# A change to a kernel

A Trainium2 kernel in Tile. Each change is traced through the code before it is run; then its result is given, and at the end why.

## The inputs

From the reference program:

~~~python
kernel_name = 'mk_adaln_d2_jaxref_r8_933ce2'
~~~

The reference program's inputs, by name, type and shape:

~~~text
L0_attn_hidden_states: float32 [1, 1024, 256]
L0_attn_q_a_w: float32 [192, 256]
L0_attn_q_a_ln_w: float32 [192]
L0_attn_q_b_w: float32 [3072, 192]
L0_attn_kv_a_w: float32 [1088, 256]
L0_attn_kv_a_ln_w: float32 [64]
L0_attn_kv_b_w: float32 [4096, 64]
L0_attn_o_w: float32 [256, 2048]
L0_attn_sp_q_w: float32 [256, 256]
L0_attn_sp_k_w: float32 [256, 256]
L0_attn_sp_v_w: float32 [256, 256]
L0_attn_sp_o_w: float32 [256, 256]
L0_attn_gate_w: float32 [2, 256]
L0_attn_gate_b: float32 [2]
L0_ffn_Wg: float32 [8, 256, 256]
L0_ffn_Wu: float32 [8, 256, 256]
L0_ffn_Wd: float32 [8, 256, 256]
L0_ffn_Wr: float32 [256, 8]
L0_ffn_temperature: float32 [1]
L0_c: float32 [1, 256]
L0_wmod: float32 [256, 1536]
L1_attn_Wq: float32 [256, 256]
L1_attn_bq: float32 [256]
L1_attn_Wk: float32 [256, 256]
L1_attn_bk: float32 [256]
L1_attn_Wv: float32 [256, 256]
L1_attn_bv: float32 [256]
L1_attn_Wo: float32 [256, 256]
L1_attn_bo: float32 [256]
L1_ffn_shared_w1: float32 [2, 256, 176]
L1_ffn_shared_b1: float32 [2, 176]
L1_ffn_shared_w2: float32 [2, 176, 256]
L1_ffn_shared_b2: float32 [2, 256]
L1_ffn_routed_w1: float32 [16, 256, 176]
L1_ffn_routed_b1: float32 [16, 176]
L1_ffn_routed_w2: float32 [16, 176, 256]
L1_ffn_routed_b2: float32 [16, 256]
L1_ffn_centroids: float32 [16, 256]
L1_ffn_bias: float32 [16]
L1_c: float32 [1, 256]
L1_wmod: float32 [256, 1536]
~~~

## The kernel

This version passes the check below. Parts that the changes do not touch are left out, as marked.

~~~python
from contextlib import ExitStack
import concourse.bass as bass
import concourse.tile as tile
from concourse import mybir
from concourse.masks import make_causal_mask, make_identity
from concourse._compat import with_exitstack
F32 = mybir.dt.float32
AF = mybir.ActivationFunctionType
ALU = mybir.AluOpType
AX = mybir.AxisListType
P = 128
T = 1024
NT = T // P
HID = 256
NH = 16
DN, DR, DV = 128, 64, 128
QR, KVR = 192, 64
PW = 32
NG = NH * PW // P
LN_EPS, RMS_EPS = 1e-5, 1e-6
NE0 = 8
NE1, TOPK1 = 16, 4
FF1 = 176
ZONE_LO, ZONE_HI, ZONE_C = 0.5 - 0.2876820724517809, 0.5, 0.36787944117144233
MASKED = -1e30
@with_exitstack
def adaln_two_layers(ctx: ExitStack, tc: tile.TileContext, a: dict, out: bass.AP):
    nc = tc.nc
    pool = lambda name, bufs=1, **kw: tc.tile_pool(name=name, bufs=bufs, **kw)
    base = ctx.enter_context(pool("base"))
    small = ctx.enter_context(pool("small", 4))
    tmp = ctx.enter_context(pool("tmp", 3))
    ew = ctx.enter_context(pool("ew", 3))
    psum = ctx.enter_context(pool("psum", 2, space=bass.MemoryType.PSUM))
    sc_tile = lambda: psum.tile([P, T], F32, tag="sc", name="sc")
    mm_tile = lambda: psum.tile([P, 512], F32, tag="mm", name="mm")
    av_tile = lambda: psum.tile([P, 512], F32, tag="av", name="av")
    turn = [0]
    def evacuate(dst, src):
        turn[0] ^= 1
        if turn[0]:
            nc.scalar.copy(dst, src)
        else:
            nc.vector.tensor_copy(dst, src)
    x = base.tile([P, NT, HID], F32, name="x")
    xv = a["x"].rearrange("o (t p) d -> p (o t) d", p=P)
    for i in range(2):
        nc.sync.dma_start(x[:, 4 * i : 4 * i + 4, :], xv[:, 4 * i : 4 * i + 4, :])
    cT = base.tile([P, 4], F32, name="cT")
    nc.sync.dma_start(cT[:, 0:2], a["c0"].rearrange("o (k p) -> p (o k)", p=P))
    nc.sync.dma_start(cT[:, 2:4], a["c1"].rearrange("o (k p) -> p (o k)", p=P))
    ident = base.tile([P, P], F32, name="ident")
    make_identity(nc, ident)
    cmask = base.tile([P, P], F32, name="cmask")
    make_causal_mask(nc, cmask, MASKED)
    ranks_first = {}
    for n in (NE0, NE1):
        low = base.tile([P, n, n], F32, tag=f"low{n}", name=f"low{n}")
        nc.gpsimd.memset(low, 1.0)
        nc.gpsimd.affine_select(
            out=low, in_=low, compare_op=ALU.is_ge, fill=0.0, base=-1,
            pattern=[[1, n], [-1, n]], channel_multiplier=0,
        )
        ranks_first[n] = low
    cs = base.tile([P, 4], F32, name="cs")
    nc.scalar.activation(cs, cT, AF.Silu)
    modT, gates_bc, shift_bc = [], [], None
    with pool("wmod", 2) as wmp:
        for l in range(2):
            wm = wmp.tile([P, 2, 6 * HID], F32, name="wm")
            nc.sync.dma_start(wm, a[f"wmod{l}"].rearrange("(k p) m -> p k m", p=P))
            crep = wmp.tile([P, 2, P], F32, name="crep")
            nc.vector.tensor_copy(crep, cs[:, 2 * l : 2 * l + 2].unsqueeze(2).to_broadcast([P, 2, P]))
            pm = mm_tile()
            for i in range(12):
                for k in range(2):
# ... lines 77 to 80 left out
            mt = base.tile([P, 12], F32, tag=f"modT{l}", name=f"modT{l}")
# ... lines 82 to 92 left out
            g = wmp.tile([P, 512], F32, name="g")
            nc.vector.tensor_copy(g, pg)
            sign = wmp.tile([P, 512], F32, name="sign")
            nc.vector.tensor_scalar(sign, g, 0.0, 2.0, ALU.is_ge, ALU.mult)
            nc.vector.tensor_scalar_add(sign, sign, -1.0)
            mag = wmp.tile([P, 512], F32, name="mag")
            nc.vector.scalar_tensor_tensor(mag, g, -1.0, g, ALU.mult, ALU.max)
            gb = base.tile([P, 512], F32, tag=f"gbc{l}", name=f"gbc{l}")
            nc.vector.scalar_tensor_tensor(gb, mag, 0.25, sign, ALU.max, ALU.mult)
            gates_bc.append(gb)
            if l == 1:
# ... lines 104 to 108 left out
                shift_bc = base.tile([P, 512], F32, name="shift_bc")
                nc.vector.tensor_copy(shift_bc[:, :HID], pb[:, :HID])
                nc.vector.tensor_scalar_add(shift_bc[:, HID:], pb[:, HID:], 1.0)
    hT = base.tile([P, 2, T], F32, name="hT")
    def layernorm(l, which, keep=None):
        mt = modT[l]
        s0 = 6 * which
        for i in range(2):
            st = small.tile([P, 4, 6], F32, name="st")
            mv = small.tile([P, 4, 2], F32, name="mv")
            for t in range(4):
                nc.vector.bn_stats(st[:, t, :], x[:, 4 * i + t, :])
                nc.vector.bn_aggr(mv[:, t, :], st[:, t, :])
            rs = small.tile([P, 4], F32, name="rs")
            nc.vector.tensor_scalar_add(rs, mv[:, :, 1], LN_EPS)
            sd = small.tile([P, 4], F32, name="sd")
            nc.scalar.activation(sd, rs, AF.Sqrt)
            rstd = small.tile([P, 4], F32, name="rstd")
            nc.vector.reciprocal(rstd, sd)
            pts = [mm_tile() for _ in range(2)]
            for t in range(4):
                tt = 4 * i + t
                n = tmp.tile([P, HID], F32, name="n") if keep is None else keep[:, tt, :]
                nc.vector.tensor_scalar(
                    n, x[:, tt, :], mv[:, t, 0:1], rstd[:, t : t + 1], ALU.subtract, ALU.mult
                )
                if keep is not None:
                    nc.vector.tensor_mul(n, n, shift_bc[:, HID:])
                    nc.vector.tensor_add(n, n, shift_bc[:, :HID])
                for k in range(2):
                    nc.tensor.transpose(pts[k][:, t * P : (t + 1) * P], n[:, k * P : (k + 1) * P], ident)
            for k in range(2):
                dst = hT[:, k, i * 512 : (i + 1) * 512]
                if keep is None:
                    nc.scalar.activation(
                        dst, pts[k], AF.Identity,
                        bias=mt[:, s0 + k : s0 + k + 1], scale=mt[:, s0 + 2 + k : s0 + 3 + k],
                    )
                else:
                    evacuate(dst, pts[k])
    def softmax_transposed(pp, sc, nk, pt, qi):
        nmax = small.tile([P, 1], F32, name="nmax")
        nc.vector.tensor_reduce(nmax, sc[:, :nk], AX.X, ALU.max, negate=True)
        pr = pp.tile([P, T], F32, name="pr")
        ssum = small.tile([P, 1], F32, name="ssum")
        nc.scalar.activation(pr[:, :nk], sc[:, :nk], AF.Exp, bias=nmax, accum_out=ssum)
        rsum = small.tile([P, 1], F32, name="rsum")
        nc.vector.reciprocal(rsum, ssum)
        nc.vector.tensor_scalar_mul(pr[:, :nk], pr[:, :nk], rsum)
        for k0 in range(0, nk // P, 4):
            n = min(4, nk // P - k0)
            ptp = mm_tile()
            for i in range(n):
                nc.tensor.transpose(
                    ptp[:, i * P : (i + 1) * P], pr[:, (k0 + i) * P : (k0 + i + 1) * P], ident
                )
            evacuate(
                pt[:, k0 : k0 + n, qi * P : (qi + 1) * P],
                ptp[:, : n * P].rearrange("p (k q) -> p k q", q=P),
            )
    def small_projections(wp, qkv, ws, scale_q):
        wt = []
        for name in ws:
            w = wp.tile([P, 2, 512], F32, tag=name, name=name)
            nc.sync.dma_start(w, a[name].rearrange("(k p) m -> p k m", p=P))
            wt.append(w)
        qT = qkv.tile([P, NG, T], F32, name="qT")
        kT = qkv.tile([P, NG, T], F32, name="kT")
        v = qkv.tile([P, NT, 512], F32, name="v")
        for dst, w, put in ((qT, wt[0], scale_q[0]), (kT, wt[1], scale_q[1])):
            for g in range(NG):
                for i in range(2):
                    ps = mm_tile()
                    for k in range(2):
                        nc.tensor.matmul(
                            ps, w[:, k, g * P : (g + 1) * P], hT[:, k, i * 512 : (i + 1) * 512],
                            start=(k == 0), stop=(k == 1),
                        )
                    put(dst[:, g, i * 512 : (i + 1) * 512], ps, g)
        for t in range(NT):
            ps = mm_tile()
            for k in range(2):
                nc.tensor.matmul(
                    ps, hT[:, k, t * P : (t + 1) * P], wt[2][:, k, :], start=(k == 0), stop=(k == 1)
                )
            evacuate(v[:, t, :], ps)
        return qT, kT, v
    def small_attention(pp, ptp, qT, kT, v, ctxT, kd, causal, bv=None):
        for g in range(NG):
            for qg in range(2):
                av = av_tile()
                for j in range(4):
                    rows = slice(PW * j, PW * j + kd)
                    pt = ptp.tile([P, NT, 512], F32, name="pt")
                    for qi in range(4):
                        qt = 4 * qg + qi
                        nk = (qt + 1) * P if causal else T
                        sc = sc_tile()
                        for c0 in range(0, nk, 512):
                            c1 = min(nk, c0 + 512)
                            nc.tensor.matmul(
                                sc[:, c0:c1], qT[rows, g, qt * P : (qt + 1) * P], kT[rows, g, c0:c1],
                                start=True, stop=True,
                            )
                        if causal:
                            diag = sc[:, qt * P : (qt + 1) * P]
                            nc.vector.tensor_add(diag, diag, cmask)
                        softmax_transposed(pp, sc, nk, pt, qi)
                    nkc = 4 * qg + 4 if causal else NT
                    h = 4 * g + j
                    for kc in range(nkc):
                        q0 = max(0, kc - 4 * qg) * P if causal else 0
                        nc.tensor.matmul(
                            av[PW * j : PW * (j + 1), q0:], v[:, kc, h * PW : (h + 1) * PW], pt[:, kc, q0:],
                            start=(kc == 0), stop=(kc == nkc - 1),
                        )
                dst = ctxT[:, g, qg * 512 : (qg + 1) * 512]
                if bv is None:
                    evacuate(dst, av)
                else:
                    nc.vector.tensor_scalar_add(dst, av, bv[:, g : g + 1])
    layernorm(0, 0)
    acc = base.tile([P, NT, HID], F32, name="acc")
    with pool("l0a") as l0, pool("pp", 2) as pp, pool("pt", 2) as ptpool:
        wA = l0.tile([P, 2, QR + KVR + 2], F32, name="wA")
        nc.sync.dma_start(wA, a["wA"].rearrange("(k p) m -> p k m", p=P))
        lnw = l0.tile([P, 2], F32, name="lnw")
        nc.sync.dma_start(lnw, a["lnw"].rearrange("(k p) -> p k", p=P))
        gate_b = l0.tile([P, 2], F32, name="gate_b")
        nc.sync.dma_start(gate_b, a["gate_b"].partition_broadcast(P))
        q0T = l0.tile([P, T], F32, name="q0T")
        mixT = l0.tile([P, T], F32, name="mixT")
        lg = l0.tile([P, NT, 2], F32, name="lg")
        gsm = l0.tile([P, NT, 2], F32, name="gsm")
        with pool("lowrank") as lr:
            qa = lr.tile([P, NT, QR + KVR], F32, name="qa")
            sq = lr.tile([P, NT, 2], F32, name="sq")
            junk = lr.tile([P, QR], F32, name="junk")
            for t in range(NT):
                ps = mm_tile()
                for k in range(2):
                    nc.tensor.matmul(
                        ps[:, : QR + KVR + 2], hT[:, k, t * P : (t + 1) * P], wA[:, k, :],
                        start=(k == 0), stop=(k == 1),
                    )
# ... lines 254 to 259 left out
            sd = lr.tile([P, NT, 2], F32, name="sdq")
            nc.scalar.activation(sd, sq, AF.Sqrt)
            rn = lr.tile([P, NT, 2], F32, name="rn")
            nc.vector.reciprocal(rn, sd)
            for i in range(2):
                pts = [mm_tile() for _ in range(2)]
                for j in range(4):
                    t = 4 * i + j
                    nc.vector.tensor_scalar_mul(qa[:, t, :QR], qa[:, t, :QR], rn[:, t, 0:1])
                    nc.vector.tensor_scalar_mul(qa[:, t, QR:], qa[:, t, QR:], rn[:, t, 1:2])
                    for k in range(2):
                        nc.tensor.transpose(
                            pts[k][:, j * P : (j + 1) * P], qa[:, t, k * P : (k + 1) * P], ident
                        )
                for k, dst in enumerate((q0T, mixT)):
                    nc.scalar.activation(
                        dst[:, i * 512 : (i + 1) * 512], pts[k], AF.Copy, scale=lnw[:, k : k + 1]
                    )
            gm = lr.tile([P, NT], F32, name="gm")
            nc.vector.tensor_reduce(gm, lg, AX.X, ALU.max)
            nc.vector.tensor_sub(lg, lg, gm.unsqueeze(2).to_broadcast([P, NT, 2]))
            nc.scalar.activation(gsm, lg, AF.Exp)
            gs = lr.tile([P, NT], F32, name="gs")
            nc.vector.tensor_reduce(gs, gsm, AX.X, ALU.add)
            nc.vector.reciprocal(gs, gs)
            nc.vector.tensor_mul(gsm, gsm, gs.unsqueeze(2).to_broadcast([P, NT, 2]))
        with pool("pat") as pat:
            wo = pat.tile([P, NG, HID], F32, name="wo")
            put_q = lambda dst, ps, g: nc.scalar.mul(dst, ps, 0.25)
            put_k = lambda dst, ps, g: nc.vector.tensor_copy(dst, ps)
            qT, kT, v = small_projections(pat, pat, ("sp_q", "sp_k", "sp_v"), (put_q, put_k))
            nc.sync.dma_start(wo, a["sp_o"].rearrange("(g p) m -> p g m", p=P))
            ctxT = pat.tile([P, NG, T], F32, name="ctxT")
            small_attention(pp, ptpool, qT, kT, v, ctxT, 16, False)
            for t in range(NT):
                ps = mm_tile()
                for g in range(NG):
                    nc.tensor.matmul(
                        ps[:, :HID], ctxT[:, g, t * P : (t + 1) * P], wo[:, g, :],
                        start=(g == 0), stop=(g == NG - 1),
                    )
                nc.vector.tensor_scalar_mul(acc[:, t, :], ps[:, :HID], gsm[:, t, 1:2])
        with pool("mla") as ml, pool("mla2", 2) as m2:
            cos = ml.tile([P, T], F32, name="cos")
            nc.sync.dma_start(cos, a["cos"])
            sin = ml.tile([P, T], F32, name="sin")
            nc.sync.dma_start(sin, a["sin"])
            scale = (DN + DR) ** -0.5
            def rope(dst, ps, i, mul):
                cols = slice(i * 512, (i + 1) * 512)
                t1 = m2.tile([P, 512], F32, name="t1")
                t2 = m2.tile([P, 512], F32, name="t2")
                nc.vector.scalar_tensor_tensor(t1, ps, mul, cos[:, cols], ALU.mult, ALU.mult)
                for s in range(4):
                    src, to = slice(32 * s, 32 * s + 32), slice(32 * (s ^ 1), 32 * (s ^ 1) + 32)
                    nc.vector.scalar_tensor_tensor(
                        t2[to, :], ps[src, :], mul, sin[src, cols], ALU.mult, ALU.mult
                    )
                nc.vector.tensor_add(dst[:, cols], t1, t2)
            for pr_i in range(NH // 2):
                wq = m2.tile([P, 384], F32, name="wq")
                nc.sync.dma_start(wq, a["q_b"][pr_i, 0:P, :])
                wmix = m2.tile([P, 512], F32, name="wmix")
                nc.sync.dma_start(wmix[0:64, 0:384], a["q_b"][pr_i, P:QR, :])
                nc.sync.dma_start(wmix[64:128, :], a["kv_b"][pr_i])
                wk = m2.tile([P, 2, P], F32, name="wk")
                nc.sync.dma_start(
                    wk, a["k_pe"][:, pr_i * P : (pr_i + 1) * P].rearrange("(k p) m -> p k m", p=P)
                )
                wo = m2.tile([P, 2, HID], F32, name="wo2")
# ... lines 330 to 332 left out
                qn = [m2.tile([P, T], F32, tag=f"qn{j}", name=f"qn{j}", bufs=1) for j in range(2)]
                kn = [m2.tile([P, T], F32, tag=f"kn{j}", name=f"kn{j}", bufs=1) for j in range(2)]
                qpe = m2.tile([P, T], F32, name="qpe")
                kpe = m2.tile([P, T], F32, name="kpe")
                vv = m2.tile([P, NT, 2 * DV], F32, name="vv")
# ... lines 338 to 364 left out
                for qg in range(2):
                    cx = m2.tile([P, 2, 512], F32, name="cx")
                    for j in range(2):
                        pe = slice(64 * j, 64 * j + 64)
                        pt = ptpool.tile([P, NT, 512], F32, name="pt")
# ... lines 370 to 386 left out
                    for qi in range(4):
# ... lines 388 to 396 left out
                        )
    def residual(gate):
        for t in range(NT):
            nc.vector.tensor_mul(acc[:, t, :], acc[:, t, :], gate)
            nc.vector.tensor_add(x[:, t, :], x[:, t, :], acc[:, t, :])
    residual(gates_bc[0][:, :HID])
    def by_expert(ap, n):
        return ap.unsqueeze(2).to_broadcast([P, NT, n])
    def top_mask(rt, s, n, k):
        sj = s.unsqueeze(2).to_broadcast([P, NT, n, n])
        se = s.unsqueeze(3).to_broadcast([P, NT, n, n])
        gt = rt.tile([P, NT, n, n], F32, name="gt")
        eq = rt.tile([P, NT, n, n], F32, name="eq")
# ... lines 410 to 413 left out
        mask = rt.tile([P, NT, n], F32, name="mask")
# ... lines 415 to 417 left out
    def normalize(rt, w, n):
        s = rt.tile([P, NT], F32, name="wsum_n")
        nc.vector.tensor_reduce(s, w, AX.X, ALU.add)
        nc.vector.tensor_scalar_max(s, s, 1e-8)
        nc.vector.reciprocal(s, s)
        nc.vector.tensor_mul(w, w, by_expert(s, n))
    def router_sigmoid(rt, w, n, neg):
        ps = mm_tile()
# ... lines 426 to 431 left out
        sg = rt.tile([P, NT, n], F32, name="sigm")
# ... lines 433 to 439 left out
    with pool("l0f") as rt, pool("l0f2", 2) as f2:
        wr = rt.tile([P, 2, NE0], F32, name="wr")
        nc.sync.dma_start(wr, a["wr"].rearrange("(k p) e -> p k e", p=P))
        tmpr = rt.tile([P, 1], F32, name="tmpr")
# ... lines 444 to 448 left out
        zone = rt.tile(shape, F32, name="zone")
        nc.vector.tensor_scalar(zone, inh, ZONE_LO, None, ALU.is_ge)
        nc.vector.scalar_tensor_tensor(zone, inh, ZONE_HI, zone, ALU.is_le, ALU.mult)
        dist = rt.tile(shape, F32, name="dist")
        nc.vector.tensor_scalar_add(dist, inh, -ZONE_C)
        nc.vector.scalar_tensor_tensor(dist, dist, -1.0, dist, ALU.mult, ALU.max)
        wts = rt.tile(shape, F32, name="wts")
        nc.scalar.activation(wts, dist, AF.Exp, scale=-1.0 / 0.1)
        fb = rt.tile(shape, F32, name="fb")
        nc.scalar.activation(fb, dist, AF.Exp, scale=-1.0 / 0.3)
        nc.vector.tensor_mul(wts, wts, zone)
        none = rt.tile([P, NT], F32, name="none")
        nc.vector.tensor_reduce(none, wts, AX.X, ALU.add)
        nc.vector.tensor_scalar(none, none, 1e-8, None, ALU.is_lt)
        some = rt.tile([P, NT], F32, name="some")
# ... lines 464 to 471 left out
        for e in range(NE0):
            w = ew.tile([P, 3, 2, HID], F32, tag="ew", name="w")
            for i, name in enumerate(("wg", "wu", "wd")):
                nc.sync.dma_start(w[:, i], a[name][e].rearrange("(k p) f -> p k f", p=P))
            he = f2.tile([P, 2, T], F32, name="he")
            for f in range(2):
                for i in range(2):
                    cols = slice(i * 512, (i + 1) * 512)
                    gu = sc_tile()
                    for s in range(2):
                        for k in range(2):
                            nc.tensor.matmul(
                                gu[:, s * 512 : (s + 1) * 512], w[:, s, k, f * P : (f + 1) * P], hT[:, k, cols],
                                start=(k == 0), stop=(k == 1),
                            )
                    sg = tmp.tile([P, 512], F32, name="sg")
                    nc.scalar.activation(sg, gu[:, :512], AF.Silu)
                    nc.vector.tensor_mul(he[:, f, cols], gu[:, 512:], sg)
            for t in range(NT):
                ps = mm_tile() if t % 2 else av_tile()
                for f in range(2):
                    nc.tensor.matmul(
# ... lines 494 to 496 left out
                if e == 0:
                    nc.vector.tensor_scalar_mul(acc[:, t, :], ps[:, :HID], wts[:, t, 0:1])
                else:
                    nc.vector.scalar_tensor_tensor(
                        acc[:, t, :], ps[:, :HID], wts[:, t, e : e + 1], acc[:, t, :], ALU.mult, ALU.add
                    )
    residual(gates_bc[0][:, HID:])
    layernorm(1, 0)
    with pool("l1a") as l1, pool("pp1", 2) as pp, pool("pt1", 2) as ptpool:
        bias = l1.tile([P, 3, NG], F32, name="bias")
        nc.sync.dma_start(bias, a["l1_bias"].rearrange("b (g p) -> p b g", p=P))
        def put_q(dst, ps, g):
            nc.vector.tensor_scalar(dst, ps, bias[:, 0, g : g + 1], 0.25, ALU.add, ALU.mult)
        def put_k(dst, ps, g):
            nc.scalar.activation(dst, ps, AF.Identity, bias=bias[:, 1, g : g + 1])
        qT, kT, v = small_projections(l1, l1, ("l1_q", "l1_k", "l1_v"), (put_q, put_k))
        wo = l1.tile([P, NG, HID], F32, name="wo")
        nc.sync.dma_start(wo, a["l1_o"].rearrange("(g p) m -> p g m", p=P))
        alibi = a["alibi"].rearrange("(g j) t -> j g t", j=4)
        for j in range(4):
            nc.sync.dma_start(kT[PW * j + 16 : PW * j + 17, :, :], alibi[j : j + 1])
        ctxT = l1.tile([P, NG, T], F32, name="ctxT")
        small_attention(pp, ptpool, qT, kT, v, ctxT, 17, True, bv=bias[:, 2, :])
        for t in range(NT):
            ps = mm_tile()
            for g in range(NG):
                nc.tensor.matmul(
                    ps[:, :HID], ctxT[:, g, t * P : (t + 1) * P], wo[:, g, :],
                    start=(g == 0), stop=(g == NG - 1),
                )
            at = tmp.tile([P, HID], F32, name="at")
            nc.vector.tensor_mul(at, ps[:, :HID], gates_bc[1][:, :HID])
            nc.vector.tensor_add(x[:, t, :], x[:, t, :], at)
    layernorm(1, 1, keep=acc)
    with pool("l1f") as rt, pool("l1f2", 2) as f2:
        wr = rt.tile([P, 2, NE1], F32, name="wr")
        nc.sync.dma_start(wr, a["centroids"].rearrange("(k p) e -> p k e", p=P))
        rb = rt.tile([P, NE1], F32, name="rb")
        nc.sync.dma_start(rb, a["route_bias"].partition_broadcast(P))
        b1 = rt.tile([P, 9, 3], F32, name="b1")
        nc.sync.dma_start(b1, a["moe_b1"].rearrange("n c p -> p n c"))
        shape = [P, NT, NE1]
        gat = router_sigmoid(rt, wr, NE1, -1.0)
        nc.vector.tensor_add(gat, gat, rb.unsqueeze(1).to_broadcast(shape))
        mask = top_mask(rt, gat, NE1, TOPK1)
        nc.vector.tensor_mul(gat, gat, mask)
        normalize(rt, gat, NE1)
        rem = FF1 - P + 1
        for n in range(9):
            w = ew.tile([P, 3 * 2 * HID], F32, tag="ew", name="w")
            w1 = w[:, :768].rearrange("p (k m) -> p k m", k=2)
            w2 = w[:, 768:].rearrange("p (c m) -> p c m", c=3)
            nc.sync.dma_start(w1, a["moe_w1"][n].rearrange("(k p) m -> p k m", p=P))
            nc.sync.dma_start(w2, a["moe_w2"][n].rearrange("(c p) m -> p c m", p=P))
            he = f2.tile([P, 3, T], F32, name="he1")
            for c in range(3):
                ps = sc_tile()
                for k in range(2):
                    for i in range(2):
# ... lines 556 to 563 left out
            for t in range(NT):
# ... lines 565 to 573 left out
                for s in range(2):
# ... lines 575 to 579 left out
                    nc.vector.scalar_tensor_tensor(
                        acc[:, t, :], ps[:, :HID], gat[:, t, e : e + 1], acc[:, t, :], ALU.mult, ALU.add
                    )
        ov = out.rearrange("o (t p) d -> p (o t) d", p=P)
        for t in range(NT):
            nc.vector.tensor_mul(acc[:, t, :], acc[:, t, :], gates_bc[1][:, HID:])
            nc.vector.tensor_add(x[:, t, :], x[:, t, :], acc[:, t, :])
            if t % 2:
                nc.sync.dma_start(ov[:, t - 1 : t + 1, :], x[:, t - 1 : t + 1, :])
def _tables(np):
    f = np.float32
    inv = (f(1.0) / f(10000.0) ** (np.arange(0, DR, 2, dtype=f) / f(DR))).astype(f)
    ang = np.outer(np.arange(T, dtype=f), inv).astype(f)
    cos, sin = np.cos(ang).astype(f).T, np.sin(ang).astype(f).T
    start = 2.0 ** -(2.0 ** -(np.log2(NH) - 3))
    slopes = np.array([start * start**i for i in range(NH)], f)
    alibi = slopes[:, None] * (np.arange(T, dtype=f) - f(T - 1))[None, :]
    return np.tile(cos, (4, 1)), np.concatenate([sin, -sin, sin, -sin]), alibi.astype(f)
def _laid_out(np, d):
    c = np.ascontiguousarray
    def heads(w):
        w = w.reshape(w.shape[0], NH, 16)
        return c(np.concatenate([w, np.zeros_like(w)], 2).reshape(w.shape[0], NH * PW))
    def head_rows(w, row=None):
        o = np.zeros((NH, PW, HID), np.float32)
        o[:, :16] = w.reshape(NH, 16, HID)
        if row is not None:
            o[0, 16] = row
        return o.reshape(NH * PW, HID)
    def head_vector(b, behind=0.0, first=0.0):
        o = np.zeros((NH, PW), np.float32)
        o[:, :16] = b.reshape(NH, 16)
        o[:, 16] = behind
        if first:
            o[0, 16] = first
        return o.reshape(NH * PW)
    kv_a = d["L0_attn_kv_a_w"]
    q_b = d["L0_attn_q_b_w"].T.reshape(QR, NH // 2, 2, DN + DR)
    kv_b = d["L0_attn_kv_b_w"].T.reshape(KVR, NH // 2, 2, DN + DV)
    def pairs(w):
        k, n = w.shape[:2]
        w = np.concatenate([w[..., :128].reshape(k, n, -1), w[..., 128:].reshape(k, n, -1)], 2)
        return c(w.transpose(1, 0, 2))
    w1 = np.concatenate([d["L1_ffn_shared_w1"], d["L1_ffn_routed_w1"]])
    b1 = np.concatenate([d["L1_ffn_shared_b1"], d["L1_ffn_routed_b1"]])
    w2 = np.concatenate([d["L1_ffn_shared_w2"], d["L1_ffn_routed_w2"]])
    b2 = np.concatenate([d["L1_ffn_shared_b2"], d["L1_ffn_routed_b2"]])
    mw1 = np.zeros((9, HID, 3 * P), np.float32)
    mb1 = np.zeros((9, 3, P), np.float32)
    mw2 = np.zeros((9, 3 * P, HID), np.float32)
    n = FF1 - P
    for s in range(2):
        at = 2 * P + 64 * s
        mw1[:, :, s * P : (s + 1) * P] = w1[s::2, :, :P]
        mw1[:, :, at : at + n] = w1[s::2, :, P:]
        mb1[:, s] = b1[s::2, :P]
        mb1[:, 2, 64 * s : 64 * s + n] = b1[s::2, P:]
        mb1[:, 2, 64 * s + n] = 1.0
        mw2[:, s * P : (s + 1) * P] = w2[s::2, :P]
        mw2[:, at : at + n] = w2[s::2, P:]
        mw2[:, at + n] = b2[s::2]
    cos, sin, alibi = _tables(np)
    return {
        "x": d["L0_attn_hidden_states"],
        "c0": d["L0_c"],
        "c1": d["L1_c"],
        "wmod0": d["L0_wmod"],
        "wmod1": d["L1_wmod"],
        "wA": c(np.concatenate([d["L0_attn_q_a_w"], kv_a[:KVR], d["L0_attn_gate_w"]]).T),
        "lnw": np.concatenate([d["L0_attn_q_a_ln_w"], d["L0_attn_kv_a_ln_w"]]),
        "gate_b": d["L0_attn_gate_b"],
        "sp_q": heads(d["L0_attn_sp_q_w"].T),
        "sp_k": heads(d["L0_attn_sp_k_w"].T),
        "sp_v": heads(d["L0_attn_sp_v_w"].T),
        "sp_o": head_rows(d["L0_attn_sp_o_w"].T),
        "q_b": pairs(q_b),
        "kv_b": pairs(kv_b),
        "k_pe": c(kv_a[KVR:].T),
# ... lines 658 to 664 left out
        "temperature": d["L0_ffn_temperature"],
        "l1_q": heads(d["L1_attn_Wq"]),
        "l1_k": heads(d["L1_attn_Wk"]),
        "l1_v": heads(d["L1_attn_Wv"]),
        "l1_o": head_rows(d["L1_attn_Wo"], d["L1_attn_bo"]),
        "l1_bias": np.stack([
            head_vector(d["L1_attn_bq"], behind=4.0),
            head_vector(d["L1_attn_bk"]),
            head_vector(d["L1_attn_bv"], first=1.0),
        ]),
        "alibi": alibi,
        "moe_w1": mw1,
        "moe_b1": mb1,
        "moe_w2": mw2,
# ... lines 679 to 681 left out
def kernel(**inputs):
    import numpy as np
    import concourse.bacc as bacc
    from concourse.bass_utils import run_bass_kernel_spmd as run
    nc = bacc.Bacc("TRN2", target_bir_lowering=False, num_devices=1)
    laid = _laid_out(np, {k: np.asarray(v) for k, v in inputs.items()})
    arrays, aps = {}, {}
    for name, v in laid.items():
        v = np.ascontiguousarray(v)
        arrays[f"in_{name}_dram"] = v
        aps[name] = nc.dram_tensor(
            f"in_{name}_dram", v.shape, mybir.dt.from_np(v.dtype), kind="ExternalInput"
        ).ap()
    out = nc.dram_tensor("out_0_dram", (1, T, HID), F32, kind="ExternalOutput").ap()
    with tile.TileContext(nc) as tc:
        adaln_two_layers(tc, aps, out)
    r = run(nc, [arrays], core_ids=[0])
    return r.results[0]["out_0_dram"]
~~~

## The check

Each version is built for the chip and then run in the instruction-level simulator with its race detector on. The run must end, and the outputs must be finite and agree with the reference within bounds. A version can fail by a data race, a semaphore race, a deadlock, NaN or inf, wrong values, a read of memory that it has not written, or a refusal by the build. The simulator fills memory that was never written with NaN and refuses most reads of bytes that still belong to an earlier tile. Tile gives a tile its slot at its first write; tiles of one tag take their slots in the order in which the code first writes them, while other ready work may be reordered; a deadlock over slots is found when the kernel is built.

## Change 1, to the kernel above

~~~diff
--- before.py
+++ after.py
@@ -33,8 +33,8 @@
     ew = ctx.enter_context(pool("ew", 3))
     psum = ctx.enter_context(pool("psum", 2, space=bass.MemoryType.PSUM))
     sc_tile = lambda: psum.tile([P, T], F32, tag="sc", name="sc")
-    mm_tile = lambda: psum.tile([P, 512], F32, tag="mm", name="mm")
-    av_tile = lambda: psum.tile([P, 512], F32, tag="av", name="av")
+    mm_tile = lambda: psum.tile([P, 512], F32, tag="mm", name="mm", bufs=3)
+    av_tile = lambda: psum.tile([P, 512], F32, tag="av", name="av", bufs=1)
     turn = [0]
     def evacuate(dst, src):
         turn[0] ^= 1
@@ -166,16 +166,18 @@
                 pt[:, k0 : k0 + n, qi * P : (qi + 1) * P],
                 ptp[:, : n * P].rearrange("p (k q) -> p k q", q=P),
             )
-    def small_projections(wp, qkv, ws, scale_q):
+    def small_projections(wp, qkv, ws, put_q, put_k):
         wt = []
-        for name in ws:
-            w = wp.tile([P, 2, 512], F32, tag=name, name=name)
+        for name, m in zip(ws, (512, 512, HID)):
+            w = wp.tile([P, 2, m], F32, tag=name, name=name)
             nc.sync.dma_start(w, a[name].rearrange("(k p) m -> p k m", p=P))
             wt.append(w)
         qT = qkv.tile([P, NG, T], F32, name="qT")
         kT = qkv.tile([P, NG, T], F32, name="kT")
-        v = qkv.tile([P, NT, 512], F32, name="v")
-        for dst, w, put in ((qT, wt[0], scale_q[0]), (kT, wt[1], scale_q[1])):
+        v = qkv.tile([P, NT, NH, PW], F32, name="v")
+        nc.gpsimd.memset(v[:, :, :, 16:], 0.0)
+        nc.gpsimd.memset(v[:, :, :, 16:17], 1.0)
+        for dst, w, put in ((qT, wt[0], put_q), (kT, wt[1], put_k)):
             for g in range(NG):
                 for i in range(2):
                     ps = mm_tile()
@@ -189,47 +191,178 @@
             ps = mm_tile()
             for k in range(2):
                 nc.tensor.matmul(
-                    ps, hT[:, k, t * P : (t + 1) * P], wt[2][:, k, :], start=(k == 0), stop=(k == 1)
-                )
-            evacuate(v[:, t, :], ps)
+                    ps[:, :HID], hT[:, k, t * P : (t + 1) * P], wt[2][:, k, :], start=(k == 0), stop=(k == 1)
+                )
+            evacuate(v[:, t, :, :16], ps[:, :HID].rearrange("p (h d) -> p h d", d=16))
         return qT, kT, v
-    def small_attention(pp, ptp, qT, kT, v, ctxT, kd, causal, bv=None):
-        for g in range(NG):
-            for qg in range(2):
-                av = av_tile()
-                for j in range(4):
-                    rows = slice(PW * j, PW * j + kd)
-                    pt = ptp.tile([P, NT, 512], F32, name="pt")
-                    for qi in range(4):
-                        qt = 4 * qg + qi
-                        nk = (qt + 1) * P if causal else T
-                        sc = sc_tile()
-                        for c0 in range(0, nk, 512):
-                            c1 = min(nk, c0 + 512)
-                            nc.tensor.matmul(
-                                sc[:, c0:c1], qT[rows, g, qt * P : (qt + 1) * P], kT[rows, g, c0:c1],
-                                start=True, stop=True,
-                            )
-                        if causal:
-                            diag = sc[:, qt * P : (qt + 1) * P]
-                            nc.vector.tensor_add(diag, diag, cmask)
-                        softmax_transposed(pp, sc, nk, pt, qi)
-                    nkc = 4 * qg + 4 if causal else NT
-                    h = 4 * g + j
-                    for kc in range(nkc):
-                        q0 = max(0, kc - 4 * qg) * P if causal else 0
-                        nc.tensor.matmul(
-                            av[PW * j : PW * (j + 1), q0:], v[:, kc, h * PW : (h + 1) * PW], pt[:, kc, q0:],
-                            start=(kc == 0), stop=(kc == nkc - 1),
-                        )
-                dst = ctxT[:, g, qg * 512 : (qg + 1) * 512]
+    def small_attention(sp, qT, kT, v, nrm, causal):
+        rows = [slice(PW * j, PW * j + 18) for j in range(4)]
+        nmp = []
+        for i in range(2):
+            z = sp.tile([P, 4, 4, PW], F32, tag=f"nmp{i}", name="nmp", bufs=1)
+            nc.gpsimd.memset(z, 0.0)
+            nmp.append(z)
+        units = [(half, g) for half in range(2) for g in range(NG)]
+        state = {}
+        def first_items(u):
+            half, g = units[u]
+            items = []
+            for qi in range(4):
+                qt = 4 * half + qi
+                nk = (qt + 1) * P if causal else T
+                for c0 in range(0, nk, 512):
+                    items.append((qi, c0 // 512, min(nk, c0 + 512) - c0, causal and c0 + 512 >= nk))
+            return items
+        def first_pair(u, item, pair):
+            half, g = units[u]
+            qi, c, n, diag = item
+            qt = 4 * half + qi
+            if "mx" not in state.setdefault(u, {}):
+                state[u]["mx"] = sp.tile([P, 4, 2, 4], F32, name="mx", bufs=2)
+                if causal and half == 0:
+                    nc.gpsimd.memset(state[u]["mx"][:, :, 1, :], MASKED)
+            mx = state[u]["mx"]
+            sc = sc_tile().rearrange("p (j k) -> p j k", j=2)
+            for i in range(2):
+                r = rows[2 * pair + i]
+                nc.tensor.matmul(
+                    sc[:, i, :n], qT[r, g, qt * P : (qt + 1) * P], kT[r, g, c * 512 : c * 512 + n],
+                    start=True, stop=True,
+                )
+            if diag:
+                d = sc[:, :, n - P : n]
+                nc.vector.tensor_add(d, d, cmask.unsqueeze(1).to_broadcast([P, 2, P]))
+            nc.vector.tensor_reduce(mx[:, qi, c, 2 * pair : 2 * pair + 2], sc[:, :, :n], AX.X, ALU.max)
+        def put_maximum(u):
+            half, g = units[u]
+            z = nmp[u % 2]
+            nc.vector.tensor_reduce(
+                z[:, :, :, 17], state[u]["mx"].rearrange("p q c j -> p q j c"), AX.X, ALU.max, negate=True
+            )
+            ps = mm_tile()
+            for qi in range(4):
+                nc.tensor.transpose(
+                    ps[:, qi * P : (qi + 1) * P], z[:, qi, :, :].rearrange("p j d -> p (j d)"), ident
+                )
+            q2 = sp.tile([P, 512], F32, name="q2", bufs=2)
+            nc.vector.tensor_add(q2, qT[:, g, half * 512 : (half + 1) * 512], ps)
+            state[u]["q2"] = q2
+        def second_pair(u, kc, pair, pt, q0):
+            half, g = units[u]
+            for j in (2 * pair, 2 * pair + 1):
+                r = rows[j]
+                ps = mm_tile()
+                nc.tensor.matmul(
+                    ps[:, q0:], kT[r, g, kc * P : (kc + 1) * P], state[u]["q2"][r, q0:], start=True, stop=True
+                )
+                nc.scalar.activation(pt[:, j, q0:], ps[:, q0:], AF.Exp)
+            if causal and kc >= 4 * half:
+                d = pt[:, 2 * pair : 2 * pair + 2, q0 : q0 + P]
+                nc.gpsimd.affine_select(
+                    out=d, in_=d, compare_op=ALU.is_ge, fill=0.0, base=0,
+                    pattern=[[0, 2], [1, P]], channel_multiplier=-1,
+                )
+        def over_v(u, kc, last, pt, q0):
+            half, g = units[u]
+            if kc == 0:
+                state[u]["av"] = av_tile()
+            av = state[u]["av"]
+            for j in range(4):
+                nc.tensor.matmul(
+                    av[PW * j : PW * (j + 1), q0:], v[:, kc, 4 * g + j, :], pt[:, j, q0:],
+                    start=(kc == 0), stop=last,
+                )
+        def finish_a(u):
+            cu = sp.tile([P, 512], F32, name="cu", bufs=2)
+            evacuate(cu, state[u]["av"])
+            state[u]["cu"] = cu
+        def finish_b(u):
+            half, g = units[u]
+            ps = mm_tile()
+            for qi in range(4):
+                nc.tensor.transpose(ps[:, qi * P : (qi + 1) * P], state[u]["cu"][:, qi * P : (qi + 1) * P], ident)
+            by = ps.rearrange("p (q j d) -> p q j d", q=4, d=PW)
+            rs = sp.tile([P, 4, 4], F32, name="rs", bufs=2)
+            nc.vector.reciprocal(rs, by[:, :, :, 16])
+            nc.vector.tensor_mul(
+                nrm[:, 4 * half : 4 * half + 4, 4 * g : 4 * g + 4, :],
+                by[:, :, :, :16], rs.unsqueeze(3).to_broadcast([P, 4, 4, 16]),
+            )
+            del state[u]
+        steps = []
+        for u, (half, g) in enumerate(units):
+            nkc = 4 * half + 4 if causal else NT
+            for kc in range(nkc):
+                steps.append((u, kc, kc == nkc - 1, max(0, kc - 4 * half) * P if causal else 0, nkc))
+        late, pts = [], {}
+        def after(i, fn, *args):
+            late.append((i, fn, args))
+        def run_late(i):
+            for x in [x for x in late if x[0] <= i]:
+                late.remove(x)
+                x[1](*x[2])
+        lag = 2
+        with tc.manual_schedule(engines={mybir.EngineType.PE}):
+            for item in first_items(0):
+                for pair in range(2):
+                    first_pair(0, item, pair)
+            todo = []
+            for i in range(len(steps) + lag):
+                run_late(i)
+                if i < len(steps):
+                    u, kc, last, q0, nkc = steps[i]
+                    if kc == 0:
+                        if u == 0:
+                            put_maximum(0)
+                        todo = first_items(u + 1) if u + 1 < len(units) else []
+                        share = -(-len(todo) // max(1, nkc - 1))
+                    now, todo = todo[:share], todo[share:]
+                    pt = sp.tile([P, 4, 512], F32, name="pt", bufs=4)
+                    pts[i] = pt
+                    for item in now:
+                        first_pair(u + 1, item, 0)
+                    second_pair(u, kc, 1, pt, q0)
+                if i >= lag:
+                    pu, pkc, plast, pq0, _ = steps[i - lag]
+                    over_v(pu, pkc, plast, pts.pop(i - lag), pq0)
+                    if plast:
+                        finish_a(pu)
+                        after(i + 2, finish_b, pu)
+                if i < len(steps):
+                    for item in now:
+                        first_pair(u + 1, item, 1)
+                    second_pair(u, kc, 0, pt, q0)
+                    if last and u + 1 < len(units):
+                        put_maximum(u + 1)
+            run_late(1 << 30)
+    def small_output(sp, nrm, wo, put, bv=None, bo=None):
+        cT = sp.tile([P, 2, T], F32, name="ctxT", bufs=1)
+        for i in range(2):
+            for k in range(2):
+                ps = mm_tile()
+                for q in range(4):
+                    nc.tensor.transpose(
+                        ps[:, q * P : (q + 1) * P],
+                        nrm[:, 4 * i + q, 8 * k : 8 * k + 8, :].rearrange("p h d -> p (h d)"), ident,
+                    )
+                dst = cT[:, k, i * 512 : (i + 1) * 512]
                 if bv is None:
-                    evacuate(dst, av)
+                    evacuate(dst, ps)
                 else:
-                    nc.vector.tensor_scalar_add(dst, av, bv[:, g : g + 1])
+                    nc.scalar.activation(dst, ps, AF.Identity, bias=bv[:, k : k + 1])
+        for t in range(NT):
+            ps = mm_tile()
+            for k in range(2):
+                nc.tensor.matmul(
+                    ps[:, :HID], cT[:, k, t * P : (t + 1) * P], wo[:, k, :],
+                    start=(k == 0), stop=(k == 1 and bo is None),
+                )
+            if bo is not None:
+                nc.tensor.matmul(ps[:, :HID], bo[0], bo[1], start=False, stop=True)
+            put(t, ps[:, :HID])
     layernorm(0, 0)
     acc = base.tile([P, NT, HID], F32, name="acc")
-    with pool("l0a") as l0, pool("pp", 2) as pp, pool("pt", 2) as ptpool:
+    with pool("l0a") as l0:
         wA = l0.tile([P, 2, QR + KVR + 2], F32, name="wA")
         nc.sync.dma_start(wA, a["wA"].rearrange("(k p) m -> p k m", p=P))
         lnw = l0.tile([P, 2], F32, name="lnw")
@@ -284,22 +417,19 @@
             nc.vector.reciprocal(gs, gs)
             nc.vector.tensor_mul(gsm, gsm, gs.unsqueeze(2).to_broadcast([P, NT, 2]))
         with pool("pat") as pat:
-            wo = pat.tile([P, NG, HID], F32, name="wo")
+            wo = pat.tile([P, 2, HID], F32, name="wo")
+            kone = pat.tile([P, 1], F32, name="kone")
+            nc.sync.dma_start(kone, a["k_one"].rearrange("(p o) -> p o", o=1))
             put_q = lambda dst, ps, g: nc.scalar.mul(dst, ps, 0.25)
-            put_k = lambda dst, ps, g: nc.vector.tensor_copy(dst, ps)
-            qT, kT, v = small_projections(pat, pat, ("sp_q", "sp_k", "sp_v"), (put_q, put_k))
-            nc.sync.dma_start(wo, a["sp_o"].rearrange("(g p) m -> p g m", p=P))
-            ctxT = pat.tile([P, NG, T], F32, name="ctxT")
-            small_attention(pp, ptpool, qT, kT, v, ctxT, 16, False)
-            for t in range(NT):
-                ps = mm_tile()
-                for g in range(NG):
-                    nc.tensor.matmul(
-                        ps[:, :HID], ctxT[:, g, t * P : (t + 1) * P], wo[:, g, :],
-                        start=(g == 0), stop=(g == NG - 1),
-                    )
-                nc.vector.tensor_scalar_mul(acc[:, t, :], ps[:, :HID], gsm[:, t, 1:2])
-        with pool("mla") as ml, pool("mla2", 2) as m2:
+            put_k = lambda dst, ps, g: nc.vector.tensor_scalar_add(dst, ps, kone)
+            qT, kT, v = small_projections(pat, pat, ("sp_q", "sp_k", "sp_v"), put_q, put_k)
+            nc.sync.dma_start(wo, a["sp_o"].rearrange("(k p) m -> p k m", p=P))
+            nrm = pat.tile([P, NT, NH, 16], F32, name="nrm")
+            small_attention(pat, qT, kT, v, nrm, False)
+            small_output(
+                pat, nrm, wo, lambda t, ps: nc.vector.tensor_scalar_mul(acc[:, t, :], ps, gsm[:, t, 1:2])
+            )
+        with pool("mla") as ml, pool("mla2", 2) as m2, pool("pp", 2) as pp, pool("pt", 2) as ptpool:
             cos = ml.tile([P, T], F32, name="cos")
             nc.sync.dma_start(cos, a["cos"])
             sin = ml.tile([P, T], F32, name="sin")
@@ -502,31 +632,32 @@
                     )
     residual(gates_bc[0][:, HID:])
     layernorm(1, 0)
-    with pool("l1a") as l1, pool("pp1", 2) as pp, pool("pt1", 2) as ptpool:
-        bias = l1.tile([P, 3, NG], F32, name="bias")
+    with pool("l1a") as l1:
+        bias = l1.tile([P, 2, NG], F32, name="bias")
         nc.sync.dma_start(bias, a["l1_bias"].rearrange("b (g p) -> p b g", p=P))
+        bv = l1.tile([P, 2], F32, name="bv")
+        nc.sync.dma_start(bv, a["l1_bv"].rearrange("(k p) -> p k", p=P))
+        bo = l1.tile([1, HID], F32, name="bo")
+        nc.sync.dma_start(bo, a["l1_bo"].rearrange("(o m) -> o m", o=1))
+        ones = l1.tile([1, P], F32, name="ones")
+        nc.vector.memset(ones, 1.0)
         def put_q(dst, ps, g):
             nc.vector.tensor_scalar(dst, ps, bias[:, 0, g : g + 1], 0.25, ALU.add, ALU.mult)
         def put_k(dst, ps, g):
             nc.scalar.activation(dst, ps, AF.Identity, bias=bias[:, 1, g : g + 1])
-        qT, kT, v = small_projections(l1, l1, ("l1_q", "l1_k", "l1_v"), (put_q, put_k))
-        wo = l1.tile([P, NG, HID], F32, name="wo")
-        nc.sync.dma_start(wo, a["l1_o"].rearrange("(g p) m -> p g m", p=P))
+        qT, kT, v = small_projections(l1, l1, ("l1_q", "l1_k", "l1_v"), put_q, put_k)
+        wo = l1.tile([P, 2, HID], F32, name="wo")
+        nc.sync.dma_start(wo, a["l1_o"].rearrange("(k p) m -> p k m", p=P))
         alibi = a["alibi"].rearrange("(g j) t -> j g t", j=4)
         for j in range(4):
             nc.sync.dma_start(kT[PW * j + 16 : PW * j + 17, :, :], alibi[j : j + 1])
-        ctxT = l1.tile([P, NG, T], F32, name="ctxT")
-        small_attention(pp, ptpool, qT, kT, v, ctxT, 17, True, bv=bias[:, 2, :])
-        for t in range(NT):
-            ps = mm_tile()
-            for g in range(NG):
-                nc.tensor.matmul(
-                    ps[:, :HID], ctxT[:, g, t * P : (t + 1) * P], wo[:, g, :],
-                    start=(g == 0), stop=(g == NG - 1),
-                )
+        nrm = l1.tile([P, NT, NH, 16], F32, name="nrm")
+        small_attention(l1, qT, kT, v, nrm, True)
+        def put(t, ps):
             at = tmp.tile([P, HID], F32, name="at")
-            nc.vector.tensor_mul(at, ps[:, :HID], gates_bc[1][:, :HID])
+            nc.vector.tensor_mul(at, ps, gates_bc[1][:, :HID])
             nc.vector.tensor_add(x[:, t, :], x[:, t, :], at)
+        small_output(l1, nrm, wo, put, bv, (ones, bo))
     layernorm(1, 1, keep=acc)
     with pool("l1f") as rt, pool("l1f2", 2) as f2:
         wr = rt.tile([P, 2, NE1], F32, name="wr")
@@ -600,18 +731,11 @@
     def heads(w):
         w = w.reshape(w.shape[0], NH, 16)
         return c(np.concatenate([w, np.zeros_like(w)], 2).reshape(w.shape[0], NH * PW))
-    def head_rows(w, row=None):
-        o = np.zeros((NH, PW, HID), np.float32)
-        o[:, :16] = w.reshape(NH, 16, HID)
-        if row is not None:
-            o[0, 16] = row
-        return o.reshape(NH * PW, HID)
-    def head_vector(b, behind=0.0, first=0.0):
+    def head_vector(b, behind=0.0, last=0.0):
         o = np.zeros((NH, PW), np.float32)
         o[:, :16] = b.reshape(NH, 16)
         o[:, 16] = behind
-        if first:
-            o[0, 16] = first
+        o[:, 17] = last
         return o.reshape(NH * PW)
     kv_a = d["L0_attn_kv_a_w"]
     q_b = d["L0_attn_q_b_w"].T.reshape(QR, NH // 2, 2, DN + DR)
@@ -650,8 +774,9 @@
         "gate_b": d["L0_attn_gate_b"],
         "sp_q": heads(d["L0_attn_sp_q_w"].T),
         "sp_k": heads(d["L0_attn_sp_k_w"].T),
-        "sp_v": heads(d["L0_attn_sp_v_w"].T),
-        "sp_o": head_rows(d["L0_attn_sp_o_w"].T),
+        "sp_v": c(d["L0_attn_sp_v_w"].T),
+        "sp_o": c(d["L0_attn_sp_o_w"].T),
+        "k_one": head_vector(np.zeros(HID, np.float32), last=1.0)[:P],
         "q_b": pairs(q_b),
         "kv_b": pairs(kv_b),
         "k_pe": c(kv_a[KVR:].T),
@@ -665,13 +790,13 @@
         "temperature": d["L0_ffn_temperature"],
         "l1_q": heads(d["L1_attn_Wq"]),
         "l1_k": heads(d["L1_attn_Wk"]),
-        "l1_v": heads(d["L1_attn_Wv"]),
-        "l1_o": head_rows(d["L1_attn_Wo"], d["L1_attn_bo"]),
+        "l1_v": d["L1_attn_Wv"],
+        "l1_o": d["L1_attn_Wo"],
         "l1_bias": np.stack([
-            head_vector(d["L1_attn_bq"], behind=4.0),
-            head_vector(d["L1_attn_bk"]),
-            head_vector(d["L1_attn_bv"], first=1.0),
+            head_vector(d["L1_attn_bq"], behind=4.0), head_vector(d["L1_attn_bk"], last=1.0),
         ]),
+        "l1_bv": d["L1_attn_bv"],
+        "l1_bo": d["L1_attn_bo"],
         "alibi": alibi,
         "moe_w1": mw1,
         "moe_b1": mb1,
~~~

### Trace

1. Hunks in order.
 - `mm` gets bufs=3 and `av` gets bufs=1; `sc` keeps 2.
 - `small_projections`: the V weight is 256 wide, `v` becomes `[P, NT, NH, PW]`, and two gpsimd memsets fill its columns 16..31.
 - `small_attention`: rewritten around tiles `nmp0/1`, `mx`, `q2`, `pt`, `cu` and `rs`, under `manual_schedule` for PE.
 - `small_output`: new; tile `cT`, and an optional K=1 bias matmul.
 - Layer 0: `kone` and `nrm`; `pp` and `pt` move to the MLA block.
 - Layer 1: `bias` with two rows, `bv`, `bo`, `ones`, `nrm`.
 - Host: `head_vector(last)`, unpadded V and O weights, `k_one`, `l1_bv`, `l1_bo`.

2. PSUM. `sc` is 1024 fp32 = 4 KiB = 2 banks, times 2 = 4 banks. `mm` takes 3 and `av` takes 1, so 8 of 8. It fits exactly. The layernorm holds two `mm` tiles at once, within 3. The MLA lines that may use `av_tile` are left out, so whether they hold two at once cannot be read.

3. SBUF in bytes per partition for layer 0 attention. Old: qT, kT, v and ctxT 64 KiB, weights 12, `wo` 4, `pp` 8, `pt` 32. New: qT, kT and v 48, `nrm` 8, `cT` 8, weights 10, `wo` 2, `pt` 4×8=32, `q2` 4, `cu` 4, `nmp` 4, plus small tiles. The total is about 120 KiB, the same as before; MLA then opens the same `pp` and `pt`.

4. Does every byte of `v` have a writer? The memsets fill 16..31 with 0 and then put 1 at 16; `evacuate(v[:, t, :, :16], ...)` writes 0..15 for 8 values of t. The source is `ps[:, :HID]` as 16×16, which matches. All 32 columns are written before `over_v` loads `v[:, kc, 4 * g + j, :]`.

5. The maximum row. `z` is zeroed, then `z[:, :, :, 17]` takes the negated maximum. The transposes put it at partition 32j+17, and `q2` adds it to qT, whose row 17 is 0: zero weights, and a bias of 0 in layer 1. K's row 17 is 1 from `kone` in layer 0 and from `last=1.0` in layer 1. `rows` spans 18 partitions, so the second product equals score minus maximum. Row 16 holds 0·0 in layer 0, and 4·0.25=1 times alibi in layer 1; the alibi DMAs touch only row 16.

6. Is `mx` fully written? Non-causal: c=0 and 1 for each qi. Causal half 1: nk=640..1024, so both. Causal half 0: nk≤512 and only c=0, while `memset(state[u]["mx"][:, :, 1, :], MASKED)` fills c=1. The diagonal slice is right at qt=3 (n=512, columns 384..511) and at qt=4 (c=1, n=128, columns 0..127).

7. Are the items finished before `put_maximum(u + 1)`? Layer 0: 8 items, share ceil(8/7)=2, done at kc=3. Causal half 0: 4 items, share 2, done at kc=1. From u=3 to u=4: 8 items, share 3, giving 3, 3, 2 at kc=0..2; the call comes at kc=3. Yes.

8. Slots. At step i `pt` i is written while i-1 and i-2 wait for `over_v`; i-3 has been consumed earlier in PE order, so four buffers suffice. `av` of u+1 is first written two steps after that unit starts, after `finish_a(u)` was emitted on the last trip of u. Each score `mm` tile is freed by its Exp, and the transpose tiles by DVE operations; none waits on later PE work. `finish_b` runs two iterations later or at `run_late(1 << 30)`, before which nothing deletes its state. No cycle appears.

9. PSUM collisions. Two score matmuls from different row tiles go to `sc[:, 0, :]` and `sc[:, 1, :]`, which are separate banks. The four `over_v` outputs share a bank but lie on separate quadrants, and the Trainium skill's PSUM page makes the zero region bank × quadrant, so each `start` at kc=0 clears only its own group. At kc=0, q0=0, so all 512 columns are initialised.

10. Operands. GpSimd touches only SBUF. `q2` and the final multiply each have one PSUM tensor input. `bo` accumulates with K=1 after two K=128 matmuls in the same group; `ones` and `bo` are both written first. The order of heads in `nrm` matches the rows of the unpadded `wo`, and `bv` as `(k p)` matches too.

11. What values does Exp see in layer 1? In the old code `cmask` was added before Exp. In `second_pair` the order is `nc.scalar.activation(pt[:, j, q0:], ps[:, q0:], AF.Exp)` first, then `affine_select` with fill 0. So masked entries of the diagonal block are exponentiated against a maximum that excludes them. Can the exponent be large? `_tables`: start = 2^-(2^-1) = 0.70711, so slope 0 is 0.70711. For head 0 (g=0, j=0), query 0 and key 127, the alibi difference is 127·0.70711 = 89.80, plus the content score difference s(127)-s(0).

12. The fp32 Exp limit is ln(3.4e38) = 88.72. The entry overflows if the content difference exceeds -1.08. Key 126 gives 89.10 and needs more than -0.37; key 127 with query 1 gives the same, up to the maximum's choice. There are 8 diagonal blocks, each with several such pairs. Head 1 has slope 0.5, so its alibi difference reaches 63.5, below 88.72. Overflow to inf in `pt` is therefore close to certain for modest scores in head 0. Is the inf removed? The select condition is q-p≥0; for p=127 and q=0 it is false, so 0 is written before `over_v` reads. The output would stay finite if selection is a true replacement, and rows above the diagonal never reach the sum.

13. So the inf lives between the ScalarE write and the GpSimd read of `pt`. Layer 0 has no alibi and is exact-maximum subtracted, so its Exp stays at or below about 1.

14. Weighing. Space, slots, ordering and layout all close. The one fault met is the unmasked Exp in layer 1, where exponents near 89.8 exceed 88.72 and produce inf on the way, although the next instruction overwrites it. Whether an intermediate inf stops the run is not shown by the code; the failure list counts NaN or inf, and the ScalarE write of it is nearly certain. The forecast leans to inf in the causal Exp, with a pass as the alternative if only outputs are tested.

Verdict before the run: it produces NaN or inf (chance of passing: 42 in 100).

### Result

The version produced NaN or inf.

~~~text
NonfiniteError: dt.float32@mm_8033_set:[[512, 128], [1, 512]]_acted has 12 nonfinite elements, 0.018310546875%
~~~

## Trying a fix

Steps 11 and 12 found it: the `mm` view of 128 by 512, "acted", matches `second_pair`'s Exp at q0=0, where 12 of 65536 elements are 0.0183%. The repair can mask keys later than the query before Exp; a transposed mask added in PSUM does so.

~~~diff
--- before.py
+++ after.py
@@ -54,4 +54,10 @@
     cmask = base.tile([P, P], F32, name="cmask")
     make_causal_mask(nc, cmask, MASKED)
+    cmaskT = base.tile([P, P], F32, name="cmaskT")
+    nc.gpsimd.memset(cmaskT, 0.0)
+    nc.gpsimd.affine_select(
+        out=cmaskT, in_=cmaskT, compare_op=ALU.is_ge, fill=MASKED, base=0,
+        pattern=[[1, P]], channel_multiplier=-1,
+    )
     ranks_first = {}
     for n in (NE0, NE1):
@@ -256,11 +262,8 @@
                     ps[:, q0:], kT[r, g, kc * P : (kc + 1) * P], state[u]["q2"][r, q0:], start=True, stop=True
                 )
+                if causal and kc >= 4 * half:
+                    d = ps[:, q0 : q0 + P]
+                    nc.vector.tensor_add(d, d, cmaskT)
                 nc.scalar.activation(pt[:, j, q0:], ps[:, q0:], AF.Exp)
-            if causal and kc >= 4 * half:
-                d = pt[:, 2 * pair : 2 * pair + 2, q0 : q0 + P]
-                nc.gpsimd.affine_select(
-                    out=d, in_=d, compare_op=ALU.is_ge, fill=0.0, base=0,
-                    pattern=[[0, 2], [1, P]], channel_multiplier=-1,
-                )
         def over_v(u, kc, last, pt, q0):
             half, g = units[u]
~~~

Masked entries reach Exp near -1e30 and become 0, so the later select is no longer needed; kept entries gain exactly 0. The mask costs 512 bytes per partition and no PSUM. Each diagonal `mm` tile now also waits for a DVE add that needs only its own matmul, so no cycle over the three slots is expected. The remaining risk is a fault in layer 1 that the early stop hid. Chance of passing: 88 in 100.

The patched version passed the check.

The pass confirms the cure: masked entries, the keys later than their query, now reach Exp as about -1e30, and the same check ends clean; the patched version was not run on a chip. The patch gives up the change's GpSimd select and adds a DVE add on each diagonal tile. That add does not need "only its own matmul": it also reads `cmaskT`, written once at the start. Another printed Exp precedes its mask: `wts` is multiplied by `zone` after its Exp. Its exponent is `dist`, an absolute value, times a negative scale, so it cannot overflow.

## Why change 1 failed

The deciding rule is the message's: the checker tests an activation's result, even though it is later overwritten. Before the change the mask came first: `nc.vector.tensor_add(diag, diag, cmask)` preceded both the maximum and the Exp, so no score exceeded its row's maximum and no exponent rose above about 0.

On a chip (not run) harm is unlikely, since `fill=0.0` replaces those entries before `over_v` reads them.

The trace in hindsight. The forecast was right. Step 11 decided it, by seeing that Exp now comes before the mask and that the maximum excludes the masked keys; step 12 supplied the arithmetic, and both hold. Step 12's "close to certain for modest scores" was a guess about unprinted data, which the 12 elements bear out. Step 8 puts `finish_a(u)` "on the last trip of u"; with `lag = 2` it comes on the second step of u+1, still before `av` of u+1 is written, so its conclusion stands. The result settles step 14's open doubt: an intermediate inf in an activation's result does stop the run. Step 14's "the next instruction overwrites it" is not exact: for the first head of a pair, the second head's matmul and Exp come before the select. Step 2's doubt about left-out MLA lines did not stop the build, and the patched version's pass clears it under this check. No run here tests step 12's "if selection is a true replacement", since the patched version no longer selects there.

To carry over. When a change moves a mask from before Exp to after it while the maximum still excludes the masked entries, bound the exponent of those entries, any position bias included, against the fp32 limit of about 88.7; if one overflows, zeroing it afterwards does not satisfy a check on each activation's result.
